# A change to a kernel

A Trainium2 kernel in raw Bass. Each change is traced through the code before it is run; then its result is given, and at the end why.

## The inputs

From the reference program:

~~~python
kernel_name = 'mk_xattn_seq_d1_seqx_r2_da25b8'
~~~

The reference program's inputs, by name, type and shape:

~~~text
x: float32 [4, 2048, 512]
ctx_1024: float32 [4, 77, 512]
mask_BxSxS2_bk1: bool [4, 2048, 77]
L0_xattn_wq: float32 [512, 512]
L0_xattn_wk: float32 [512, 512]
L0_xattn_wv: float32 [512, 512]
L0_xattn_wo: float32 [512, 512]
L0_xattn_gamma: float32 [512]
L0_xattn_beta: float32 [512]
~~~

## The kernel

This version passes the check below. Parts that the changes do not touch are left out, as marked.

~~~python
import numpy as np
import concourse.bass as bass
from concourse import mybir
from contextlib import ExitStack
P = 128
NB, LQ, D, H, HD, LK = 4, 2048, 512, 16, 32, 77
KT = D // P
T = NB * LQ // P
NBLK = T // 4
TB = LQ // P
GW = 4 * LK
PW = 2 * LK
NG = 4
HH = H // 2
KM = 64
KR = 16
VC = (0, P, 3 * LK, NB * LK)
SCALE = float(np.float32(1.0) / np.sqrt(np.float32(HD)))
EPS = 1e-5
MASKED = -3.0e38
XR = 2
NX = 3
YS = 2
STEPS = [(t, 4) for t in range(0, T - 4, 4)] + [(T - 4, 2), (T - 2, 2)]
STEP_OF = {t + r: e for e, (t, n) in enumerate(STEPS) for r in range(n)}
E = len(STEPS)
PARTS = [(1, 0), (1, 1), (0, 0), (0, 1)]
VALUES = {t: STEP_OF[t - 5] for t in range(5, T - 4, 4)}
LAG = 6
VA, VB = 3, 4
PLACE = {0: 0, 2: 1, 5: 2}
LAST = T - 8
VFIN = T - 6
XADD = T - 2
def slot(o):
    return o % 2 if o < LAST else 2 + o - LAST
def consts(o):
    return 3 * o if o < VFIN else 3 * VFIN + 2 * (o - VFIN)
def cross_attention_layernorm(nc, x, xT, ctxT, mask, wq, wk, wv, wo, gamma, beta, out):
    f32, f32r, u8 = mybir.dt.float32, mybir.dt.float32r, mybir.dt.uint8
    ALU = mybir.AluOpType
    ACT = mybir.ActivationFunctionType
    AX = mybir.AxisListType
    x_v = x.rearrange("(t p) d -> t p d", p=P)
    out_v = out.rearrange("(t p) d -> t p d", p=P)
    def w_v(w):
        return w.rearrange("(k p) n -> p k n", p=P)
    ctx = ExitStack()
    with ctx:
        def sb(name, shape, dt=f32):
            return ctx.enter_context(nc.sbuf_tensor(name, shape, dt))
        def sem(name):
            return ctx.enter_context(nc.semaphore(name))
        wqh = sb("wqh", [P, KT, D], f32r)
        wql = sb("wql", [P, KT, D], f32r)
        woh = sb("woh", [P, KT, D], f32r)
        wol = sb("wol", [P, KT, D], f32r)
        kh = sb("kh", [P, NG, NB, GW], f32r)
        kd = sb("kd", [P, NG, 2, NB, PW], f32r)
# ... lines 60 to 64 left out
        gam = sb("gam", [P, D])
        bet = sb("bet", [P, D])
        ident = sb("ident", [P, P])
        mhalf = sb("mhalf", [P, 1])
        xraw = sb("xraw", [P, NX, D])
        with ExitStack() as split:
            xh = split.enter_context(nc.sbuf_tensor("xh", [P, 2, KT, D], f32r))
            xl = split.enter_context(nc.sbuf_tensor("xl", [P, 2, KT, D], f32r))
        zt = sb("zt", [P, 4 * KT, D])
        pr = sb("pr", [P, H, LK])
        pn = sb("pn", [P, 2, 5, P])
        nm = sb("nm", [P, 2, H])
        sm = sb("sm", [P, 2, H])
        rec = sb("rec", [P, 2, H])
        ptr = sb("ptr", [P, 2, 5, D])
        st = sb("st", [P, 2 + T - LAST, 6])
        mv = sb("mv", [P, 2 + T - LAST, 2])
        rs = sb("rs", [P, 2 + T - LAST, 3])
        ql0 = sb("ql0", [P, NG, D], f32r)
        ql1 = sb("ql1", [P, NG, D], f32r)
        with ExitStack() as start:
            def early(name, shape):
                return start.enter_context(nc.sbuf_tensor(name, shape, f32))
            wk_sb = early("wk_sb", [P, KT, D])
            wq_raw = early("wq_raw", [P, KT, D])
            early("unused", [P, KT, D])
            wo_raw = early("wo_raw", [P, KT, D])
            wv_sb = early("wv_sb", [P, KT, D])
            ctx_sb = early("ctx_sb", [P, KT, NB * LK])
            vs = early("vs", [P, 3, 4, 2, 2, HD])
        qd = sb("qd", [P, NG, 2, D], f32r)
        qn = sb("qn", [P, NG, D], f32r)
        ah = sb("ah", [P, NG, D], f32r)
        al = sb("al", [P, NG, D], f32r)
        z = sb("z", [P, 2, D])
        y = sb("y", [P, YS, D])
        xres = sb("xres", [P, XR, D])
        ql = (ql0, ql1)
        kt = ptr[:, 1].rearrange("p c q -> p (c q)")[:, 0:NG * NB * PW].rearrange("p (g b k) -> p g b k", g=NG, b=NB)
        def x_of(n):
            return (xraw[:, n] if n < NX else ptr[:, 0, 4, :] if n < KT else wo_raw[:, n - KT, :] if n < 2 * KT
                    else xraw[:, (n - 2 * KT) % NX])
        def x_arrived(n):
            return (d_x[n], 16) if n < 2 * KT else (d_xt[(n - 2 * KT) % NX], 16 * ((n - 2 * KT) // NX + 1))
        def z_of(o):
            return z[:, o % 2] if o < VFIN else zt[:, o - VFIN if o < VFIN + KT else o - VFIN + KT]
        def y_of(o):
            return y[:, o % YS] if o < LAST else z_of(o)
        bank = [ctx.enter_context(nc.psum_tensor(f"bank{i}", [P, 512], f32)) for i in range(8)]
        SB, PTB, AVB, MB = bank[0:2], bank[2:4], bank[4:6], bank[6:8]
        d_k = [sem(f"d_k{k}") for k in range(KT)]
        d_wq = [sem(f"d_wq{k}") for k in range(KT)]
        d_wv, d_wo = (sem(n) for n in ("d_wv", "d_wo"))
        d_vm = [sem(f"d_vm{i}") for i in range(2)]
        d_msk, d_gb = [sem(f"d_msk{i}") for i in range(2)], sem("d_gb")
        d_x = [sem(f"d_x{n}") for n in range(2 * KT)]
        d_xt = [sem(f"d_xt{i}") for i in range(NX)]
        d_xr = [sem(f"d_xr{i}") for i in range(XR)]
        d_y = [sem(f"d_y{i}") for i in range(YS)]
        d_kd = [sem(f"d_kd{g}") for g in range(NG)]
        d_qd = [sem(f"d_qd{g}") for g in range(NG)]
        d_end, d_xe = sem("d_end"), sem("d_xe")
        p_k, p_v, p_q, p_s, p_tp, p_pv, p_o = (
            sem(n) for n in ("p_k", "p_v", "p_q", "p_s", "p_tp", "p_pv", "p_o"))
        a_w, a_k, a_v, a_xh, a_qh, a_pt, a_exp, a_ah, a_ap = (
            sem(n) for n in ("a_w", "a_k", "a_v", "a_xh", "a_qh", "a_pt", "a_exp", "a_ah", "a_ap"))
        v_z, v_w, v_k, v_pf, v_ps, v_ql, v_st, v_max, v_sum, v_rec, v_al, v_res, v_bs, v_bn, v_y = (
            sem(n) for n in ("v_z", "v_w", "v_k", "v_pf", "v_ps", "v_ql", "v_st", "v_max", "v_sum", "v_rec",
                             "v_al", "v_res", "v_bs", "v_bn", "v_y"))
        g_z, g_vz, g_id, g_xl, g_wo, g_norm, g_c, g_ap, g_y = (
            sem(n) for n in ("g_z", "g_vz", "g_id", "g_xl", "g_wo", "g_norm", "g_c", "g_ap", "g_y"))
# ... lines 136 to 146 left out
        def out_bank(o):
            return SB[o % 2] if o >= XADD else misc_bank(("o", o))
        def misc_bank(use):
            return AVB[use[1] - 2] if use in (("q", 2), ("q", 3)) else MB[place[use] % 2]
        def misc_free(pe, use):
            n = place[use] - 2
            if n < 0:
                return
            kind, i = misc[n]
            if kind == "q":
                pe.wait_ge(v_ql, i + 1)
            elif kind == "o":
                pe.wait_ge(v_res, i + 1)
            else:
                pe.wait_ge(v_al, 4 * i + 2)
        def av_bank(e, part):
            return {(1, 0): PTB[1], (1, 1): misc_bank(("v", e)), (0, 0): AVB[0], (0, 1): AVB[1]}[part]
        def columns(e):
            t, n = STEPS[e]
            return slice((t % 4) * P, (t % 4 + n) * P)
        block = ctx.enter_context(nc.Block())
        @block.sync
        def _(sp):
            for k in range(KT):
                sp.dma_start(ctx_sb[:, k, :], ctxT[:, k, :]).then_inc(d_k[k], 16)
                sp.dma_start(wk_sb[:, k, :], w_v(wk)[:, k, :]).then_inc(d_k[k], 16)
            def load_slice(n):
                if n >= 2 * KT:
                    sp.wait_ge(g_xl, n - NX + 1 if n >= 2 * KT + NX else n - 2 * KT + 1)
                sp.dma_start(x_of(n), xT[n // KT, :, n % KT, :]).then_inc(x_arrived(n)[0], 16)
            def load_res(t):
                if t >= XR:
                    sp.wait_ge(v_res, t - XR + 1)
                sp.dma_start(xres[:, t % XR], x_v[t]).then_inc(d_xr[t % XR], 16)
            def load_mask(b):
                if b >= 2:
                    sp.wait_ge(v_st, NG * TB * (b - 1))
                    sp.wait_ge(v_ps, b - 1)
                sp.dma_start(msk[:, b % 2].rearrange("p t k -> p (t k)"),
                             mask[:, b * TB * LK:(b + 1) * TB * LK]).then_inc(d_msk[b % 2], 16)
            def place_v(b):
                for i in range(3):
                    lo, hi = max(0, VC[i] - b * LK), min(LK, VC[i + 1] - b * LK)
                    n, at = min(hi, KM) - lo, lo + b * LK - VC[i]
                    if n > 0:
                        for e in range(2):
                            sp.dma_start(vm[KM * e + lo:KM * e + lo + n, b].rearrange("p s h d -> p s (h d)"),
                                         vs[at:at + n, i, :, e].rearrange("p s h d -> p s (h d)")).then_inc(d_vm[b > 0], 16)
                    if lo < hi == LK:
                        for e in range(2):
                            for s in range(4):
                                row = KM * e + KR * s + KR
                                sp.dma_start(vr[row + KM - LK:row, b, :, s % 2, :],
                                             vs[at + KM - lo:at + LK - lo, i, s, e]).then_inc(d_vm[b > 0], 16)
            def pair_k(g):
                sp.wait_ge(a_k, 4 * g + 4)
                for u in range(2):
                    sp.dma_start(kd[0:64, g, u].bitcast(f32), kh[64 * u:64 * u + 64, g, :, u * PW:(u + 1) * PW].bitcast(f32)
                                 ).then_inc(d_kd[g], 16)
                sp.wait_ge(v_k, 4 * g + 4)
                sp.dma_start(kd[64:128, g, 0].bitcast(f32), kt[0:64, g]).then_inc(d_kd[g], 16)
            def double_q(i):
                blk, m = i // 4, i % 4
                if blk >= 1:
                    sp.wait_ge(p_s, NG * (4 * blk - 1) + m + 1)
                sp.wait_ge(a_qh, i + 1)
                for u in range(2):
                    for v in range(2):
                        sp.dma_start(qd[64 * v:64 * v + 64, m, u].bitcast(f32), qn[64 * u:64 * u + 64, m].bitcast(f32)
                                     ).then_inc(d_qd[m], 16)
            for k in range(KT):
                sp.dma_start(wq_raw[:, k, :], w_v(wq)[:, k, :]).then_inc(d_wq[k], 16)
                load_slice(k)
            sp.dma_start(wv_sb[:], w_v(wv)).then_inc(d_wv, 16)
            for n in range(4, 8):
                load_slice(n)
            load_mask(0)
            sp.wait_ge(v_z, 1)
            sp.wait_ge(g_z, 1)
            pair_k(0)
            pair_k(1)
            double_q(0)
            double_q(1)
            pair_k(2)
            double_q(2)
            pair_k(3)
            double_q(3)
            for n in range(8, 11):
                load_slice(n)
            sp.wait_ge(g_xl, 2 * KT)
            sp.dma_start(wo_raw[:], w_v(wo)).then_inc(d_wo, 16)
            load_mask(1)
            sp.dma_start(gam[:], gamma.partition_broadcast(P)).then_inc(d_gb, 16)
            sp.dma_start(bet[:], beta.partition_broadcast(P)).then_inc(d_gb, 16)
            for t in range(T + LAG):
                if t % 4 == 3 and t < T - 4:
                    double_q(t + 1)
                    double_q(t + 2)
                if t >= 1 and t + 10 < 4 * NBLK:
                    load_slice(t + 10)
                if t == 0:
                    sp.wait_ge(g_vz, 1)
                if t in PLACE:
                    sp.wait_ge(a_v, PLACE[t] + 1)
                    for b in ((0,), (1, 2), (3,))[PLACE[t]]:
                        place_v(b)
                if t in (TB + 1, 2 * TB + 1):
                    load_mask(t // TB + 1)
                o = t - LAG - 2
                if 0 <= o < LAST:
                    sp.wait_ge(g_y, o + 1)
                    sp.dma_start(out_v[o], y_of(o)).then_inc(d_y[o % YS], 16)
                if t % 4 == 3 and t < T - 4:
                    double_q(t + 3)
                    double_q(t + 4)
                if t == 5:
                    sp.wait_ge(d_vm[1], 32 * 16)
                    for o in range(XR):
                        load_res(o)
                if 0 <= t - LAG < VFIN - XR:
                    load_res(t - LAG + XR)
                if t == T - 8:
# ... lines 269 to 271 left out
            for o in range(LAST, T):
                if o < VFIN:
                    sp.wait_ge(g_y, o + 1)
                else:
                    sp.wait_ge(v_y, 2 * (o - VFIN + 1))
                sp.dma_start(out_v[o], y_of(o)).then_inc(d_end, 16)
# ... lines 278 to 281 left out
        def _(pe):
            for k in range(KT):
                pe.wait_ge(d_k[k], 32)
                for g in range(NG):
                    mm = nc.tensor.matmul(bank[g][:, 0:NB * LK], wk_sb[:, k, g * P:(g + 1) * P], ctx_sb[:, k, :],
                                          start=(k == 0), stop=(k == KT - 1))
                    if k == KT - 1:
                        mm.then_inc(p_k, 1)
            def project_v(i, ks=range(KT)):
                if i == 0:
                    pe.wait_ge(d_wv, 16)
                if ks[0] == 0:
                    if i < 2:
                        pe.wait_ge(v_ql, i + 3)
                    else:
                        pe.wait_ge(a_v, 1)
                for k in ks:
                    last = nc.tensor.matmul(AVB[i % 2][0:VC[i + 1] - VC[i], :], ctx_sb[:, k, VC[i]:VC[i + 1]], wv_sb[:, k, :],
                                            start=(k == 0), stop=(k == KT - 1))
                if ks[-1] == KT - 1:
                    last.then_inc(p_v, 1)
            def project_q_slice(i, k):
                blk, m = i // 4, i % 4
                for n, (w, s) in enumerate(((wqh, xh), (wqh, xl), (wql, xh))):
                    last = nc.tensor.matmul(misc_bank(("q", i))[:], w[:, k, m * P:(m + 1) * P], s[:, blk % 2, k, :],
                                            start=(k == 0 and n == 0), stop=(k == KT - 1 and n == 2))
                if k == KT - 1:
                    last.then_inc(p_q, 1)
            def project_q(i):
                if i >= 4:
                    misc_free(pe, ("q", i))
                    pe.wait_ge(g_xl, 4 * (i // 4 + 1))
                for k in range(KT):
                    project_q_slice(i, k)
            def scores(t, groups):
                blk, r = t // 4, t % 4
                for g in groups:
                    i = NG * t + g
                    if t == 0:
                        pe.wait_ge(v_k, 4 * g + 4)
                        pe.wait_ge(d_kd[g], 48)
                    pe.wait_ge(v_ql, 4 * blk + g + 1)
                    if i >= 2:
                        pe.wait_ge(v_st, i - 1)
                    o = SB[i % 2]
                    nc.tensor.matmul(o[:, 0:GW], ql[blk % 2][:, g, r * P:(r + 1) * P], kh[:, g, t // TB, :],
                                     start=True, stop=False)
                    if r == 0:
                        pe.wait_ge(d_qd[g], 64 * (blk + 1))
                    for u in range(2):
                        last = nc.tensor.matmul(o[:, u * PW:(u + 1) * PW], qd[:, g, u, r * P:(r + 1) * P],
                                                kd[:, g, u, t // TB, :], start=False, stop=(u == 1))
                    last.then_inc(p_s, 1)
            def transpose_p(t, half, after=None):
                n = 2 * t + half
                pe.wait_ge(g_norm, n + 1)
                if n >= 1:
                    pe.wait_ge(a_pt, n)
                for s in range(4):
                    last = nc.tensor.transpose(PTB[0][:, s * P:(s + 1) * P], pn[:, half, s, :], ident[:])
                last.then_inc(p_tp, 1)
                if after is not None:
                    pe.wait_ge(v_al, 4 * after + 1)
                nc.tensor.transpose(PTB[1][:, 0:P], pn[:, half, 4, :], ident[:]).then_inc(p_tp, 1)
            def weigh_v(e):
                t, n = STEPS[e]
# ... lines 348 to 369 left out
            def add_x(t):
                pe.wait_ge(d_xe, 16 * (T - VFIN))
                pe.wait_ge(v_st, NG * T - 1 + t % 2)
                nc.tensor.matmul(out_bank(t)[:], ident[:], z_of(t), start=True, stop=False)
            def project_o(t):
# ... lines 375 to 379 left out
                if t == 0:
                    pe.wait_ge(g_wo, 2 * KT)
                    pe.wait_ge(d_vm[1], 32 * 16)
                for i, (half, gi) in enumerate(PARTS):
                    k = 2 * half + gi
                    pe.wait_ge(v_al, 4 * STEP_OF[t] + i + 1)
                    for w, s in ((ah, woh), (ah, wol), (al, woh)):
                        last = nc.tensor.matmul(o[:], w[:, k, r * P:(r + 1) * P], s[:, k, :],
                                                start=(n == 0), stop=(w is al and i == KT - 1))
                        n += 1
                last.then_inc(p_o, 1)
            for k in range(KT):
                pe.wait_ge(v_w, k + 1)
                pe.wait_ge(g_xl, k + 1)
                project_q_slice(0, k)
                project_q_slice(1, k)
            project_q(2)
            project_q(3)
            project_v(0)
            for t in range(T - 4):
                scores(t, (0, 1))
                if t == 0:
                    project_v(1)
                if t == 1:
                    pe.wait_ge(g_id, 2)
                if t == VA:
                    project_v(2, range(0, 2))
                if t == VB:
                    project_v(2, range(2, 4))
                if t % 4 == 3:
                    project_q(t + 4)
                elif t >= LAG:
                    project_o(t - LAG)
                if t in VALUES:
                    weigh_v(VALUES[t])
                    scores(t, (2, 3))
                    if t < LAG:
                        project_q(t + 4)
                    transpose_p(t - 1, 0, after=VALUES[t])
                else:
                    if t >= 1:
                        transpose_p(t - 1, 0)
                    scores(t, (2, 3))
                if t % 4 == 3:
                    if t >= LAG:
# ... lines 425 to 463 left out
        def _(act):
            def keep(dst, src):
                return nc.scalar.activation(dst, src, ACT.Copy)
            def keep_x(n):
                act.wait_ge(*x_arrived(n))
                if n // KT >= 2:
                    act.wait_ge(p_q, 4 * (n // KT - 1))
                keep(xh[:, n // KT % 2, n % KT, :], x_of(n)).then_inc(a_xh, 1)
            def keep_q(i):
                blk, m = i // 4, i % 4
                act.wait_ge(p_q, i + 1)
                if i == 0:
                    act.wait_ge(v_w, KT)
                if blk >= 1:
                    act.wait_ge(d_qd[m], 64 * blk)
                    act.wait_ge(v_ql, i - 3)
                keep(qn[:, m, :], misc_bank(("q", i))[:]).then_inc(a_qh, 1)
            def keep_pt(t, half):
                n = 2 * t + half
                cols = slice((t % 4) * P, (t % 4 + 1) * P)
                act.wait_ge(p_tp, 2 * n + 1)
                if t >= 4:
                    act.wait_ge(p_pv, 4 * STEP_OF[t // 4 * 4 - 4] + 4)
                keep(ptr[:, half, 0:4, cols], PTB[0][:].rearrange("p (c q) -> p c q", c=4))
                act.wait_ge(p_tp, 2 * n + 2)
                keep(ptr[:, half, 4, cols], PTB[1][:, 0:P]).then_inc(a_pt, 1)
            def exps(t, half):
                act.wait_ge(v_max, 2 * t + half + 1)
                for h in range(HH * half, HH * half + HH):
                    s = pr[:, h, :]
                    last = nc.scalar.activation(s, s, ACT.Exp, bias=nm[:, t % 2, h:h + 1], scale=1.0)
                last.then_inc(a_exp, 1)
            def keep_a(e):
                t, n = STEPS[e]
                if e == 0:
                    act.wait_ge(g_wo, 2 * KT)
                for i, part in enumerate(PARTS):
                    act.wait_ge(p_pv, 4 * e + i + 1)
                    if t >= 4:
                        act.wait_ge(p_o, t + n - 4)
                    keep(ah[:, 2 * part[0] + part[1], columns(e)], av_bank(e, part)[:, 0:n * P]).then_inc(a_ah, 1)
            def standardise(o):
                e = slot(o)
                act.wait_ge(g_c, consts(o) + 3)
                if YS <= o < LAST:
                    act.wait_ge(d_y[o % YS], 16 * (o // YS))
                nc.scalar.activation(y_of(o), z_of(o), ACT.Identity, bias=rs[:, e, 2:3],
                                     scale=rs[:, e, 1:2]).then_inc(a_ap, 1)
            def keep_k(g):
                act.wait_ge(p_k, g + 1)
                for j in range(4):
                    rows = slice(32 * j, 32 * j + 32)
                    nc.scalar.activation(kh[rows, g, :, j * LK:(j + 1) * LK],
                                         bank[g][rows, 0:NB * LK].rearrange("p (b k) -> p b k", b=NB), ACT.Copy,
                                         scale=SCALE).then_inc(a_k, 1)
            def keep_v(i):
                n = VC[i + 1] - VC[i]
                act.wait_ge(p_v, i + 1)
                keep(vs[0:n, i].rearrange("p s e h d -> p (s e h d)"), AVB[i % 2][0:n, :]).then_inc(a_v, 1)
            for k in range(KT):
                act.wait_ge(d_wq[k], 16)
                keep(wqh[:, k, :], wq_raw[:, k, :]).then_inc(a_w, 1)
                keep_x(k)
            act.wait_ge(v_z, 1)
            keep_k(0)
            keep_k(1)
            keep_q(0)
            keep_q(1)
            keep_k(2)
            keep_x(4)
            keep_q(2)
            keep_k(3)
            keep_x(5)
            keep_q(3)
            for n in range(6, 8):
                keep_x(n)
            keep_v(0)
            for t in range(T - 4):
                if t % 4 > 0:
                    keep_q(t + 3)
                if t >= 2:
                    keep_pt(t - 2, 1)
                if 1 <= t and t + 8 < 4 * NBLK:
                    keep_x(t + 8)
                if t > LAG:
                    standardise(t - LAG - 1)
                exps(t, 0)
                if t == 0:
                    keep_x(8)
                if t == 0:
                    keep_v(1)
                if t == VB:
                    keep_v(2)
                if t in VALUES:
                    keep_a(VALUES[t])
                if t >= 1:
                    keep_pt(t - 1, 0)
                if t % 4 == 3:
                    keep_q(t + 4)
                exps(t, 1)
            keep_pt(T - 6, 1)
            exps(T - 4, 0)
            standardise(T - 11)
            keep_pt(T - 5, 0)
            exps(T - 4, 1)
            keep_pt(T - 5, 1)
            exps(T - 3, 0)
            keep_a(E - 3)
            keep_pt(T - 4, 0)
# ... lines 573 to 585 left out
            keep_pt(T - 2, 1)
            exps(T - 1, 1)
            keep_pt(T - 1, 0)
            keep_pt(T - 1, 1)
            keep_a(E - 1)
        @block.vector
        def _(dve):
            nc.vector.memset(kh[:].bitcast(f32), 0.0).then_inc(v_z, 1)
            def low_k(g):
                for j in range(4):
                    rows = slice(32 * j, 32 * j + 32)
                    dve.wait_ge(a_k, 4 * g + j + 1)
                    nc.vector.scalar_tensor_tensor(
                        out=(kd[rows, g, 1] if j >= 2 else kt[rows, g].bitcast(f32r))[:, :, j % 2 * LK:(j % 2 + 1) * LK],
                        in0=bank[g][rows, 0:NB * LK].rearrange("p (b k) -> p b k", b=NB), scalar=SCALE,
                        in1=kh[rows, g, :, j * LK:(j + 1) * LK].bitcast(f32), op0=ALU.mult,
                        op1=ALU.subtract).then_inc(v_k, 1)
            def mask_all(b):
                ts = slice(b * TB, (b + 1) * TB)
                nc.vector.tensor_reduce(pf[:, 0], msk[:, b % 2], AX.X, ALU.min).then_inc(v_pf, 1)
                dve.wait_ge(v_pf, 2 * b + 1)
                nc.vector.tensor_scalar(pf[:, 1], pf[:, 0], MASKED, 10.0, ALU.mult, ALU.mult).then_inc(v_pf, 1)
                dve.wait_ge(v_pf, 2 * b + 2)
                nc.vector.tensor_tensor(poison[:, ts], pf[:, 1], pf[:, 1], ALU.subtract).then_inc(v_ps, 1)
            def low_q(i):
                blk, m = i // 4, i % 4
                dve.wait_ge(a_qh, i + 1)
                nc.vector.tensor_tensor(ql[blk % 2][:, m, :], misc_bank(("q", i))[:],
                                        qn[:, m, :].bitcast(f32), ALU.subtract).then_inc(v_ql, 1)
            def mask_max(t, half):
                b = t // TB
                if half == 0:
                    dve.wait_ge(d_msk[b % 2], 16 * (b // 2 + 1))
                if t >= 1:
                    dve.wait_ge(g_norm, 2 * (t - 1) + half + 1)
                for g in (2 * half, 2 * half + 1):
                    i = NG * t + g
                    dve.wait_ge(p_s, i + 1)
                    nc.vector.scalar_tensor_tensor(
                        out=pr[:, 4 * g:4 * g + 4, :],
                        in0=msk[:, b % 2, t % TB, :].unsqueeze(1).broadcast_to([P, 4, LK]), scalar=MASKED,
                        in1=SB[i % 2][:, 0:GW].rearrange("p (h k) -> p h k", h=4),
                        op0=ALU.mult, op1=ALU.add).then_inc(v_st, 1)
                dve.wait_ge(v_st, NG * t + 2 * half + 2)
                nc.vector.tensor_reduce(nm[:, t % 2, HH * half:HH * half + HH], pr[:, HH * half:HH * half + HH, :],
                                        AX.X, ALU.max, negate=True).then_inc(v_max, 1)
            def row_sums(t, half):
                hs = slice(HH * half, HH * half + HH)
                n = 2 * t + half + 1
                dve.wait_ge(a_exp, n)
                nc.vector.tensor_reduce(sm[:, t % 2, hs], pr[:, hs, :], AX.X, ALU.add).then_inc(v_sum, 1)
                dve.wait_ge(v_sum, n)
                nc.vector.reciprocal(rec[:, t % 2, hs], sm[:, t % 2, hs]).then_inc(v_rec, 1)
            def low_a(e, parts):
                n, cols = STEPS[e][1], columns(e)
                for i in parts:
                    g = 2 * PARTS[i][0] + PARTS[i][1]
                    dve.wait_ge(a_ah, 4 * e + i + 1)
                    nc.vector.tensor_tensor(al[:, g, cols], av_bank(e, PARTS[i])[:, 0:n * P],
                                            ah[:, g, cols].bitcast(f32), ALU.subtract).then_inc(v_al, 1)
            def residual(o):
                e = slot(o)
# ... lines 648 to 665 left out
            def finish_1(o):
                dve.wait_ge(v_bn, o + 1)
                nc.vector.scalar_tensor_tensor(out=y_of(o), in0=z_of(o) if o < XADD else out_bank(o)[:],
                                               scalar=mv[:, slot(o), 0:1], in1=gam[:], op0=ALU.subtract, op1=ALU.mult).then_inc(v_y, 1)
            def finish_2(o):
                dve.wait_ge(v_y, 2 * (o - VFIN) + 1)
                dve.wait_ge(g_c, consts(o) + 2)
                nc.vector.scalar_tensor_tensor(out=y_of(o), in0=y_of(o), scalar=rs[:, slot(o), 1:2], in1=bet[:],
                                               op0=ALU.mult, op1=ALU.add).then_inc(v_y, 1)
            for k in range(KT):
                dve.wait_ge(a_w, k + 1)
                nc.vector.tensor_tensor(wql[:, k, :], wq_raw[:, k, :], wqh[:, k, :].bitcast(f32),
                                        ALU.subtract).then_inc(v_w, 1)
            dve.wait_ge(g_z, 2)
            low_k(0)
            low_k(1)
            low_q(0)
            low_q(1)
            low_k(2)
            low_q(2)
            low_k(3)
            low_q(3)
            for t in range(T - 4):
                if t >= 1:
                    row_sums(t - 1, 1)
                if t in VALUES:
                    low_q(t + 3)
                mask_max(t, 0)
                if t % 4 > 0 and t not in VALUES:
                    low_q(t + 3)
                if t in VALUES:
                    if t >= LAG:
                        residual(t - LAG)
                    low_a(VALUES[t], (0, 1))
                mask_max(t, 1)
                if t % 4 == 3:
                    low_q(t + 4)
# ... lines 703 to 705 left out
                elif t >= LAG:
                    residual(t - LAG)
                if t % TB == 2:
                    mask_all(t // TB)
            row_sums(T - 5, 1)
# ... lines 711 to 749 left out
            finish_2(T - 2)
            finish_1(T - 1)
            finish_2(T - 1)
        @block.gpsimd
        def _(pool):
            nc.gpsimd.memset(kd[:].bitcast(f32), 0.0).then_inc(g_z, 1)
            nc.gpsimd.memset(kt, 0.0).then_inc(g_z, 1)
            nc.gpsimd.memset(mhalf[:], -0.5)
            nc.gpsimd.memset(ident[:], 0.0).then_inc(g_id, 1)
            pool.wait_ge(g_id, 1)
            nc.gpsimd.affine_select(out=ident[:], in_=ident[:], compare_op=ALU.not_equal, fill=1.0, base=0,
                                    pattern=[[-1, P]], channel_multiplier=1).then_inc(g_id, 1)
            nc.gpsimd.memset(vr[:], 0.0).then_inc(g_vz, 1)
            def low_x(n):
                pool.wait_ge(a_xh, n + 1)
                if n // KT >= 2:
                    pool.wait_ge(p_q, 4 * (n // KT - 1))
                nc.gpsimd.tensor_tensor(xl[:, n // KT % 2, n % KT, :], x_of(n),
                                        xh[:, n // KT % 2, n % KT, :].bitcast(f32), ALU.subtract).then_inc(g_xl, 1)
            def split_wo(k):
                pool.wait_ge(d_wo, 16)
                nc.gpsimd.tensor_copy(woh[:, k, :], wo_raw[:, k, :]).then_inc(g_wo, 1)
                pool.wait_ge(g_wo, 2 * k + 1)
                nc.gpsimd.tensor_tensor(wol[:, k, :], wo_raw[:, k, :], woh[:, k, :].bitcast(f32), ALU.subtract).then_inc(g_wo, 1)
            def normalise(t, half):
                hs = slice(HH * half, HH * half + HH)
                pool.wait_ge(v_rec, 2 * t + half + 1)
                if t >= 1:
                    pool.wait_ge(p_tp, 2 * (2 * (t - 1) + half) + 2)
                nc.gpsimd.tensor_tensor(pn[:, half, 0:4, :].rearrange("p s (e k) -> p (s e) k", e=2), pr[:, hs, 0:KM],
                                        rec[:, t % 2, hs].unsqueeze(2).broadcast_to([P, HH, KM]), ALU.mult)
                nc.gpsimd.tensor_tensor(pn[:, half, 4, :].rearrange("p (e s k) -> p s e k", e=2, s=4),
                                        pr[:, hs, LK - KR:LK].rearrange("p (s e) k -> p s e k", e=2),
                                        rec[:, t % 2, hs].rearrange("p (s e) -> p s e", e=2).unsqueeze(3)
                                        .broadcast_to([P, 4, 2, KR]), ALU.mult).then_inc(g_norm, 1)
            def deviation(o):
                e = slot(o)
                pool.wait_ge(v_ps, o // TB + 1)
                pool.wait_ge(v_bn, o + 1)
                if 2 <= o < LAST:
                    pool.wait_ge(a_ap, o - 1)
                nc.gpsimd.tensor_scalar(rs[:, e, 0:1], mv[:, e, 1:2], EPS, poison[:, o:o + 1], ALU.add,
                                        ALU.add).then_inc(g_c, 1)
                pool.wait_ge(g_c, consts(o) + 1)
                nc.gpsimd.tensor_tensor(rs[:, e, 1:2], rs[:, e, 0:1], mhalf[:], ALU.pow).then_inc(g_c, 1)
                if o < VFIN:
                    pool.wait_ge(g_c, consts(o) + 2)
                    nc.gpsimd.tensor_scalar(rs[:, e, 2:3], mv[:, e, 0:1], -1.0, rs[:, e, 1:2], ALU.mult,
                                            ALU.mult).then_inc(g_c, 1)
            def gain_and_shift(o):
                pool.wait_ge(a_ap, o + 1)
                nc.gpsimd.tensor_tensor(y_of(o), y_of(o), gam[:], ALU.mult).then_inc(g_ap, 1)
                pool.wait_ge(g_ap, o + 1)
                nc.gpsimd.tensor_tensor(y_of(o), y_of(o), bet[:], ALU.add).then_inc(g_y, 1)
            for n in range(8):
                low_x(n)
            for t in range(T - 4):
                if t > LAG:
                    deviation(t - LAG - 1)
                if t >= 1:
                    normalise(t - 1, 1)
                if t == LAG + 2:
                    pool.wait_ge(d_gb, 32)
                if t >= LAG + 2:
                    gain_and_shift(t - LAG - 2)
                if t + 8 < 4 * NBLK:
                    low_x(t + 8)
                normalise(t, 0)
                if 1 <= t <= KT:
                    split_wo(t - 1)
            deviation(T - 11)
            normalise(T - 5, 1)
            gain_and_shift(T - 12)
            normalise(T - 4, 0)
            normalise(T - 4, 1)
            gain_and_shift(T - 11)
# ... lines 826 to 845 left out
def kernel(x, ctx_1024, mask_BxSxS2_bk1, L0_xattn_wq, L0_xattn_wk, L0_xattn_wv, L0_xattn_wo,
# ... lines 847 to 862 left out
    args = [nc.dram_tensor(n, a.shape, mybir.dt.from_np(a.dtype), kind="ExternalInput").ap() for n, a in arrays.items()]
    out = nc.dram_tensor("out", [NB * LQ, D], mybir.dt.float32, kind="ExternalOutput").ap()
# ... lines 865 to 868 left out
~~~

## The check

Each version is built for the chip and then run in the instruction-level simulator with its race detector on. The run must end, and the outputs must be finite and agree with the reference within bounds. A version can fail by a data race, a semaphore race, a deadlock, NaN or inf, wrong values, a read of memory that it has not written, or a refusal by the build. The simulator fills memory that was never written with NaN and refuses most reads of bytes that still belong to an earlier tile.

## Change 1, to the kernel above

~~~diff
--- before.py
+++ after.py
@@ -27,7 +27,6 @@
 PARTS = [(1, 0), (1, 1), (0, 0), (0, 1)]
 VALUES = {t: STEP_OF[t - 5] for t in range(5, T - 4, 4)}
 LAG = 6
-VA, VB = 3, 4
 PLACE = {0: 0, 2: 1, 5: 2}
 LAST = T - 8
 VFIN = T - 6
@@ -87,8 +86,8 @@
                 return start.enter_context(nc.sbuf_tensor(name, shape, f32))
             wk_sb = early("wk_sb", [P, KT, D])
             wq_raw = early("wq_raw", [P, KT, D])
-            early("unused", [P, KT, D])
-            wo_raw = early("wo_raw", [P, KT, D])
+            early("place_qn", [P, KT, D])
+            early("place_ah", [P, KT, D])
             wv_sb = early("wv_sb", [P, KT, D])
             ctx_sb = early("ctx_sb", [P, KT, NB * LK])
             vs = early("vs", [P, 3, 4, 2, 2, HD])
@@ -100,21 +99,25 @@
         y = sb("y", [P, YS, D])
         xres = sb("xres", [P, XR, D])
         ql = (ql0, ql1)
-        kt = ptr[:, 1].rearrange("p c q -> p (c q)")[:, 0:NG * NB * PW].rearrange("p (g b k) -> p g b k", g=NG, b=NB)
+        qk = [ah] + [qn] * (NBLK - 1)
+        kt = qd[:].rearrange("p m u q -> p (m u q)")[:, 2 * NG * D - NG * NB * PW:].rearrange("p (g b k) -> p g b k", g=NG, b=NB)
         def x_of(n):
-            return (xraw[:, n] if n < NX else ptr[:, 0, 4, :] if n < KT else wo_raw[:, n - KT, :] if n < 2 * KT
+            return (xraw[:, n] if n < NX else ptr[:, 0, 4, :] if n < KT else ptr[:, 1, n - KT, :] if n < 2 * KT
                     else xraw[:, (n - 2 * KT) % NX])
         def x_arrived(n):
             return (d_x[n], 16) if n < 2 * KT else (d_xt[(n - 2 * KT) % NX], 16 * ((n - 2 * KT) // NX + 1))
         def z_of(o):
             return z[:, o % 2] if o < VFIN else zt[:, o - VFIN if o < VFIN + KT else o - VFIN + KT]
+        def wo_of(k):
+            return (gam, bet)[k % 2]
         def y_of(o):
             return y[:, o % YS] if o < LAST else z_of(o)
         bank = [ctx.enter_context(nc.psum_tensor(f"bank{i}", [P, 512], f32)) for i in range(8)]
         SB, PTB, AVB, MB = bank[0:2], bank[2:4], bank[4:6], bank[6:8]
         d_k = [sem(f"d_k{k}") for k in range(KT)]
         d_wq = [sem(f"d_wq{k}") for k in range(KT)]
-        d_wv, d_wo = (sem(n) for n in ("d_wv", "d_wo"))
+        d_wo = [sem(f"d_wo{k}") for k in range(KT)]
+        d_wv = sem("d_wv")
         d_vm = [sem(f"d_vm{i}") for i in range(2)]
         d_msk, d_gb = [sem(f"d_msk{i}") for i in range(2)], sem("d_gb")
         d_x = [sem(f"d_x{n}") for n in range(2 * KT)]
@@ -204,11 +207,13 @@
                     sp.dma_start(kd[0:64, g, u].bitcast(f32), kh[64 * u:64 * u + 64, g, :, u * PW:(u + 1) * PW].bitcast(f32)
                                  ).then_inc(d_kd[g], 16)
                 sp.wait_ge(v_k, 4 * g + 4)
-                sp.dma_start(kd[64:128, g, 0].bitcast(f32), kt[0:64, g]).then_inc(d_kd[g], 16)
+                sp.dma_start(kd[64:128, g, 0].bitcast(f32), kt[0:64, g].bitcast(f32)).then_inc(d_kd[g], 16)
             def double_q(i):
                 blk, m = i // 4, i % 4
-                if blk >= 1:
-                    sp.wait_ge(p_s, NG * (4 * blk - 1) + m + 1)
+                sp.wait_ge(p_s, NG * (4 * blk - 1) + m + 1)
+                if i == 4:
+                    for g in range(NG):
+                        sp.wait_ge(d_kd[g], 48)
                 sp.wait_ge(a_qh, i + 1)
                 for u in range(2):
                     for v in range(2):
@@ -223,21 +228,13 @@
             load_mask(0)
             sp.wait_ge(v_z, 1)
             sp.wait_ge(g_z, 1)
-            pair_k(0)
-            pair_k(1)
-            double_q(0)
-            double_q(1)
-            pair_k(2)
-            double_q(2)
-            pair_k(3)
-            double_q(3)
             for n in range(8, 11):
                 load_slice(n)
-            sp.wait_ge(g_xl, 2 * KT)
-            sp.dma_start(wo_raw[:], w_v(wo)).then_inc(d_wo, 16)
+            for g in range(NG):
+                pair_k(g)
+            for k in range(2):
+                sp.dma_start(wo_of(k)[:], w_v(wo)[:, k, :]).then_inc(d_wo[k], 16)
             load_mask(1)
-            sp.dma_start(gam[:], gamma.partition_broadcast(P)).then_inc(d_gb, 16)
-            sp.dma_start(bet[:], beta.partition_broadcast(P)).then_inc(d_gb, 16)
             for t in range(T + LAG):
                 if t % 4 == 3 and t < T - 4:
                     double_q(t + 1)
@@ -259,6 +256,13 @@
                 if t % 4 == 3 and t < T - 4:
                     double_q(t + 3)
                     double_q(t + 4)
+                if t in (2, 3):
+                    sp.wait_ge(g_wo, 2 * (t - 1))
+                    sp.dma_start(wo_of(t)[:], w_v(wo)[:, t, :]).then_inc(d_wo[t], 16)
+                if t == 7:
+                    sp.wait_ge(g_wo, 2 * KT)
+                    sp.dma_start(gam[:], gamma.partition_broadcast(P)).then_inc(d_gb, 16)
+                    sp.dma_start(bet[:], beta.partition_broadcast(P)).then_inc(d_gb, 16)
                 if t == 5:
                     sp.wait_ge(d_vm[1], 32 * 16)
                     for o in range(XR):
@@ -319,15 +323,23 @@
                     i = NG * t + g
                     if t == 0:
                         pe.wait_ge(v_k, 4 * g + 4)
-                        pe.wait_ge(d_kd[g], 48)
                     pe.wait_ge(v_ql, 4 * blk + g + 1)
                     if i >= 2:
                         pe.wait_ge(v_st, i - 1)
                     o = SB[i % 2]
                     nc.tensor.matmul(o[:, 0:GW], ql[blk % 2][:, g, r * P:(r + 1) * P], kh[:, g, t // TB, :],
                                      start=True, stop=False)
+                    if blk == 0:
+                        nc.tensor.matmul(o[:, 0:PW], qk[0][0:64, g, r * P:(r + 1) * P], kt[0:64, g, t // TB, :],
+                                         start=False, stop=False)
+                        nc.tensor.matmul(o[:, 0:GW], qk[0][:, g, r * P:(r + 1) * P], kh[:, g, t // TB, :], start=False, stop=False)
+                        nc.tensor.matmul(o[:, PW:GW], qk[0][64:128, g, r * P:(r + 1) * P], kd[64:128, g, 1, t // TB, :],
+                                         start=False, stop=True).then_inc(p_s, 1)
+                        continue
                     if r == 0:
-                        pe.wait_ge(d_qd[g], 64 * (blk + 1))
+                        pe.wait_ge(d_qd[g], 64 * blk)
+                        if blk == 1:
+                            pe.wait_ge(d_kd[g], 48)
                     for u in range(2):
                         last = nc.tensor.matmul(o[:, u * PW:(u + 1) * PW], qd[:, g, u, r * P:(r + 1) * P],
                                                 kd[:, g, u, t // TB, :], start=False, stop=(u == 1))
@@ -394,18 +406,17 @@
                 project_q_slice(0, k)
                 project_q_slice(1, k)
             project_q(2)
+            scores(0, (0, 1))
             project_q(3)
             project_v(0)
             for t in range(T - 4):
-                scores(t, (0, 1))
-                if t == 0:
-                    project_v(1)
+                if t >= 1:
+                    scores(t, (0, 1))
                 if t == 1:
                     pe.wait_ge(g_id, 2)
-                if t == VA:
-                    project_v(2, range(0, 2))
-                if t == VB:
-                    project_v(2, range(2, 4))
+                    project_v(1)
+                if t == 2:
+                    project_v(2)
                 if t % 4 == 3:
                     project_q(t + 4)
                 elif t >= LAG:
@@ -474,10 +485,11 @@
                 act.wait_ge(p_q, i + 1)
                 if i == 0:
                     act.wait_ge(v_w, KT)
-                if blk >= 1:
-                    act.wait_ge(d_qd[m], 64 * blk)
+                if blk >= 2:
                     act.wait_ge(v_ql, i - 3)
-                keep(qn[:, m, :], misc_bank(("q", i))[:]).then_inc(a_qh, 1)
+                if blk >= 2:
+                    act.wait_ge(d_qd[m], 64 * (blk - 1))
+                keep(qk[blk][:, m, :], misc_bank(("q", i))[:]).then_inc(a_qh, 1)
             def keep_pt(t, half):
                 n = 2 * t + half
                 cols = slice((t % 4) * P, (t % 4 + 1) * P)
@@ -495,8 +507,6 @@
                 last.then_inc(a_exp, 1)
             def keep_a(e):
                 t, n = STEPS[e]
-                if e == 0:
-                    act.wait_ge(g_wo, 2 * KT)
                 for i, part in enumerate(PARTS):
                     act.wait_ge(p_pv, 4 * e + i + 1)
                     if t >= 4:
@@ -534,6 +544,7 @@
             keep_q(2)
             keep_k(3)
             keep_x(5)
+            exps(0, 0)
             keep_q(3)
             for n in range(6, 8):
                 keep_x(n)
@@ -547,13 +558,12 @@
                     keep_x(t + 8)
                 if t > LAG:
                     standardise(t - LAG - 1)
-                exps(t, 0)
-                if t == 0:
+                if t >= 1:
+                    exps(t, 0)
+                else:
                     keep_x(8)
-                if t == 0:
-                    keep_v(1)
-                if t == VB:
-                    keep_v(2)
+                if 1 <= t < 3:
+                    keep_v(t)
                 if t in VALUES:
                     keep_a(VALUES[t])
                 if t >= 1:
@@ -596,7 +606,7 @@
                     rows = slice(32 * j, 32 * j + 32)
                     dve.wait_ge(a_k, 4 * g + j + 1)
                     nc.vector.scalar_tensor_tensor(
-                        out=(kd[rows, g, 1] if j >= 2 else kt[rows, g].bitcast(f32r))[:, :, j % 2 * LK:(j % 2 + 1) * LK],
+                        out=(kd[rows, g, 1] if j >= 2 else kt[rows, g])[:, :, j % 2 * LK:(j % 2 + 1) * LK],
                         in0=bank[g][rows, 0:NB * LK].rearrange("p (b k) -> p b k", b=NB), scalar=SCALE,
                         in1=kh[rows, g, :, j * LK:(j + 1) * LK].bitcast(f32), op0=ALU.mult,
                         op1=ALU.subtract).then_inc(v_k, 1)
@@ -611,7 +621,7 @@
                 blk, m = i // 4, i % 4
                 dve.wait_ge(a_qh, i + 1)
                 nc.vector.tensor_tensor(ql[blk % 2][:, m, :], misc_bank(("q", i))[:],
-                                        qn[:, m, :].bitcast(f32), ALU.subtract).then_inc(v_ql, 1)
+                                        qk[blk][:, m, :].bitcast(f32), ALU.subtract).then_inc(v_ql, 1)
             def mask_max(t, half):
                 b = t // TB
                 if half == 0:
@@ -683,6 +693,7 @@
             low_q(1)
             low_k(2)
             low_q(2)
+            mask_max(0, 0)
             low_k(3)
             low_q(3)
             for t in range(T - 4):
@@ -690,7 +701,8 @@
                     row_sums(t - 1, 1)
                 if t in VALUES:
                     low_q(t + 3)
-                mask_max(t, 0)
+                if t >= 1:
+                    mask_max(t, 0)
                 if t % 4 > 0 and t not in VALUES:
                     low_q(t + 3)
                 if t in VALUES:
@@ -753,7 +765,6 @@
         @block.gpsimd
         def _(pool):
             nc.gpsimd.memset(kd[:].bitcast(f32), 0.0).then_inc(g_z, 1)
-            nc.gpsimd.memset(kt, 0.0).then_inc(g_z, 1)
             nc.gpsimd.memset(mhalf[:], -0.5)
             nc.gpsimd.memset(ident[:], 0.0).then_inc(g_id, 1)
             pool.wait_ge(g_id, 1)
@@ -767,10 +778,10 @@
                 nc.gpsimd.tensor_tensor(xl[:, n // KT % 2, n % KT, :], x_of(n),
                                         xh[:, n // KT % 2, n % KT, :].bitcast(f32), ALU.subtract).then_inc(g_xl, 1)
             def split_wo(k):
-                pool.wait_ge(d_wo, 16)
-                nc.gpsimd.tensor_copy(woh[:, k, :], wo_raw[:, k, :]).then_inc(g_wo, 1)
+                pool.wait_ge(d_wo[k], 16)
+                nc.gpsimd.tensor_copy(woh[:, k, :], wo_of(k)[:]).then_inc(g_wo, 1)
                 pool.wait_ge(g_wo, 2 * k + 1)
-                nc.gpsimd.tensor_tensor(wol[:, k, :], wo_raw[:, k, :], woh[:, k, :].bitcast(f32), ALU.subtract).then_inc(g_wo, 1)
+                nc.gpsimd.tensor_tensor(wol[:, k, :], wo_of(k)[:], woh[:, k, :].bitcast(f32), ALU.subtract).then_inc(g_wo, 1)
             def normalise(t, half):
                 hs = slice(HH * half, HH * half + HH)
                 pool.wait_ge(v_rec, 2 * t + half + 1)
@@ -801,7 +812,12 @@
                 nc.gpsimd.tensor_tensor(y_of(o), y_of(o), gam[:], ALU.mult).then_inc(g_ap, 1)
                 pool.wait_ge(g_ap, o + 1)
                 nc.gpsimd.tensor_tensor(y_of(o), y_of(o), bet[:], ALU.add).then_inc(g_y, 1)
-            for n in range(8):
+            for n in range(4):
+                low_x(n)
+            pool.wait_ge(v_w, KT)
+            pool.wait_ge(p_k, NG)
+            nc.gpsimd.memset(kt.bitcast(f32), 0.0).then_inc(g_z, 1)
+            for n in range(4, 8):
                 low_x(n)
             for t in range(T - 4):
                 if t > LAG:
~~~

### Trace

**1. The diff, hunk by hunk.**
- `VA, VB` are removed.
- The early tensors `unused` and `wo_raw` become `place_qn` and `place_ah`, with the same shapes.
- `qk = [ah] + [qn]*15` is new. `kt` moves from `ptr[:, 1]` into the tail of `qd`. `x_of(4..7)` moves to `ptr[:, 1, 0..3]`. `wo_of(k)` is `gam` or `bet`. `d_wo` becomes four semaphores.
- `pair_k` gets a bitcast. `double_q` runs from i=4 only and waits on `d_kd` at i=4.
- SP: slices 8–10 load before `pair_k`. `wo` loads by k. `gamma` and `beta` load at t=7.
- `scores` has a four-matmul path for blk 0 and a new `d_qd` count, and its `d_kd` wait moves to blk 1.
- PE: `scores(0,(0,1))` precedes `project_q(3)`. `project_v(1)` and `project_v(2)` run at t=1 and t=2.
- ACT: `keep_q` writes `qk[blk]` and loses its blk-1 waits. `keep_a` loses `g_wo`. `exps(0,0)` moves early, and `keep_v(t)` runs at t=1,2.
- DVE: `low_k` output dtype, `low_q` reads `qk`, early `mask_max(0,0)`.
- Pool: the `kt` memset moves after `low_x(3)`, and `split_wo` reads `wo_of`.

**2. Overlay of early tensors.** The names `place_qn` and `place_ah` point to stack-order reuse after `start` closes. In fp32 elements per partition, that gives:
- `qd` (4096) over `wk_sb` and `wq_raw`.
- `qn` and `ah` over the two placeholders.
- `al` over `wv_sb`.
- `z` and part of `y` over `ctx_sb` (1232).
- The rest of `y` and part of `xres` over `vs` (1536).

`kt` holds 4·4·154 = 2464 elements from offset 1632. It covers the tail of `wk_sb` and all of `wq_raw`.

**3. Does the `kt` memset meet the earlier readers?** `pool.wait_ge(p_k, NG)` covers PE's reads of `wk_sb`. `pool.wait_ge(v_w, KT)` covers DVE's reads of `wq_raw`, and each of those followed `a_w`, which covers ACT's reads. DVE's `wait_ge(g_z, 2)` precedes `low_k(0)`. The count reaches 2 only with both memsets. Pool's path to the memset needs `a_xh` ≥ 4 and `v_w` ≥ 4, neither of which depends on `low_k`, so no cycle forms.

**4. Readers of `kt` against the first `qd` writes.** PE reads `kt` for t=0..3. `double_q(4)` writes `qd[:, 0]`, elements 0..1023, after `p_s` ≥ 13, and that range lies below 1632. `double_q(5)` writes 1024..2047 after `p_s` ≥ 14. It overlaps `kt` group 0 (1632..2247), last read at i=12. `double_q(6)` writes 2048..3071 after `p_s` ≥ 15, against groups 0–2 (group 2 is 2864..3479, last read at i=14). `double_q(7)` waits for 16. `pair_k`'s DMA reads are covered by `d_kd[g]` ≥ 48, which is the full three DMAs.

**5. Blk-0 matmuls.** The first has `start=True` over columns 0:308, and the other three add into written columns.
- `kt[0:64]` carries heads j=0,1, with zeros off the block from the memset.
- `kd[64:128, g, 1]` carries j=2,3 from `low_k`, over the `kd` memset.
- `pair_k` writes `kd[0:64]` and `kd[64:128, g, 0]`, which are disjoint from that read.
- The sum is ql·kh + qh·kh + qh·kl.

All operands are f32r, and each pair starts on the same partition. The Trainium skill, page "PSUM — Partial Sum Buffer", warns about two row tiles of one tiling mode writing one bank together. Here rows 0:64 and rows 64:128 are separated by a full 128-row matmul and write disjoint columns. Disjoint columns alone do not remove a collision on the chip, so this remains a residual risk.

**6. SB banks at the early `scores`.** `SB` is bank 0 and bank 1, which held K groups 0 and 1. For g=0 PE waits `v_k` ≥ 4, and for g=1 `v_k` ≥ 8. `low_k` follows `a_k`, so both readers are finished. The bank-2 and bank-3 readers finish before the transposes, since `scores(0,(2,3))` waits `v_k` ≥ 16.

**7. Cycle in the prologue?**
- `scores(0,(0,1))` needs `v_ql` ≥ 2, which comes from `keep_q(1)`.
- `mask_max(0,0)` needs `p_s` ≥ 2 and `d_msk[0]`, which SP issues with no prior wait.
- ACT reaches `exps(0,0)` after `keep_k(3)` and `keep_x(5)`. `low_q(2)` needs only `keep_q(2)`.
- `keep_q(3)` needs `project_q(3)`, which has no wait.
- `project_v(0)` needs `v_ql` ≥ 3.

Every wait has its producer earlier in the chain.

**8. `project_v` and `keep_v` moved.**
- `project_v(1)` writes bank 5 after `v_ql` ≥ 4.
- `project_v(2)` writes bank 4 after `a_v` ≥ 1.
- `keep_v(1)` at ACT t=1 follows `keep_q(4)` and `exps(1,0)`, which need `scores(1,(0,1))`, issued before `project_v(1)`.
- `project_q(4)` must be issued in PE's t=0 trip. That line is left out, and the diff does not touch it.
- SP's `PLACE` waits for `a_v` 1, 2, 3 at t=0, 2, 5. ACT at t=2 needs slice 10, already issued, and at t=3 slice 11 from SP t=1, so nothing blocks.

**9. `ah` as storage for block-0 q.** `keep_q(0..3)` writes it first, and no DMA now targets those bytes. Its readers are `low_q(0..3)` and the scores for t ≤ 3. `keep_a(0)` at t=5 waits on `p_pv`, incremented by PE matmuls issued after those scores. The Trainium skill, page "TensorE: Matmul & The Clock Gate", states that matmuls complete in program order. PE also waited `v_ql` ≥ 4 before them. ACT's own earlier writes are covered through `a_qh`. The removed `g_wo` wait guarded `wo_raw` under `ah`, which is gone.

**10. `qn` and `d_qd` counts.** `keep_q(4..7)` are the first writes to `qn`. Each `double_q` adds 64. For blk 1 PE waits for 64, and for blk 15 it waits for 960, which is 15 calls. `keep_q` at blk 2 waits 64, the blk-1 reads, plus `v_ql` ≥ i−3. The next increments on `d_qd[m]` wait for `a_qh` ≥ i+1 and for `p_s`, so both waiters have passed.

**11. x slices 4–7 in `ptr[:, 1, 0..3]`.** Before, `kt` lay there. The first overwrite is `keep_pt(0,1)` at ACT t=2, after `p_tp` ≥ 3. That transpose waited `g_norm` ≥ 2. Pool increments `g_norm` after `low_x(4..7)` in its own stream. PE also waited `g_xl` ≥ 8 in `project_q(4)`, and that wait orders the reads explicitly. Slices 8–10 keep their `g_xl` ≥ 1..3 waits.

**12. `gam` and `bet` as staging for `wo`.** `w_v(wo)[:, k, :]` is [128, 512], matching both tensors.
- SP t=2 waits `g_wo` ≥ 2, meaning k=0 has read `gam`. SP t=3 waits `g_wo` ≥ 4, meaning k=1 has read `bet`.
- SP t=7 waits for 8. Pool waits `d_gb` ≥ 32 at t=8, before `gain_and_shift(0)`.

Is there a cycle at SP t=3? There `double_q(6)` and `double_q(7)` need `p_s` ≥ 16 before `wo[3]` is issued.
- Pool needs `wo[3]` only at the end of its t=4 trip, after `normalise(4,0)`.
- `wo[2]` is issued at SP t=2 and needed at the end of Pool t=3.
- PE's scores for t=3 need `v_st`, which needs `g_norm` from t=2.
- `keep_q(7)` follows `project_q(7)` at PE t=3.

The chain resolves. `project_o(0)` keeps `g_wo` ≥ 8.

**13. Weighing.** No printed line leads to a fault. The riskiest new access is `double_q(5..7)` overwriting `kt` inside `qd`, closed by `sp.wait_ge(p_s, NG * (4 * blk - 1) + m + 1)` and the `d_kd` waits. The remaining risks are the two 64-row matmuls into one bank and the unprinted parts of the PE loop, `weigh_v`, `residual` and `project_o`. The forecast is a pass.

Verdict before the run: it passes the check (chance of passing: 69 in 100).

### Result

The version failed with a data race.

~~~text
PsumBankConflict: PSUM bank conflict (core 0): PE WRITE(bank0) and the earlier PE WRITE(bank0) both use PSUM bank 0, partitions 0-31, and nothing orders them: the earlier instruction is PE instruction #54 and engine PE is only synchronized with PE instructions through #37. PSUM collision: two Tensor Engine matmuls from different row tiles (stationary operands at SBUF partitions 0 and 64, tiling mode 64x128) write the same PSUM bank quadrant (partitions 0-127 and 0-127) without ordering. The PE array runs different row tiles of one tiling mode concurrently; on trn2 this is NRT error 1004 (PSUM_COLLISION) at 4 or more fp32 columns per matmul and silently wrong sums at 1-2 columns.
Prior Instruction I-956 :  PE Matmult out=[dt.float32@bank0_set:[[512, 128], [1, 154]]] in=[dt.float32r@qd_set+1632:[[4096, 64], [1, 154]], dt.float32r@ah_set:[[2048, 64], [1, 128]]] start_tensor_calc=False stop_tensor_calc=False tile_size=(64, 128) tile_position=(0, 0) 
Current Instruction I-958 :  PE Matmult out=[dt.float32@bank0_set+154:[[512, 128], [1, 154]]] in=[dt.float32r@kd_set+316008:[[4928, 64], [1, 154]], dt.float32r@ah_set+131072:[[2048, 64], [1, 128]]] start_tensor_calc=False stop_tensor_calc=True tile_size=(64, 128) tile_position=(64, 0)  update:S[p_s]++1
~~~

## Trying a fix

Step 5 named it: I-956 (`qk[0][0:64]` with `kt[0:64]`) and I-958 (`qk[0][64:128]` with `kd[64:128, g, 1]`) are row tiles 0 and 64 writing bank 0. For the checker, the full-row matmul between does not order them. The repair can remove one tile; `kt` rows 64:128 are already zero.

~~~diff
--- before.py
+++ after.py
@@ -331,5 +331,5 @@
                                      start=True, stop=False)
                     if blk == 0:
-                        nc.tensor.matmul(o[:, 0:PW], qk[0][0:64, g, r * P:(r + 1) * P], kt[0:64, g, t // TB, :],
+                        nc.tensor.matmul(o[:, 0:PW], qk[0][:, g, r * P:(r + 1) * P], kt[:, g, t // TB, :],
                                          start=False, stop=False)
                         nc.tensor.matmul(o[:, 0:GW], qk[0][:, g, r * P:(r + 1) * P], kh[:, g, t // TB, :], start=False, stop=False)
~~~

The `kt` matmul becomes full-row, so row tile 64 is the only partial tile of block 0 in the SB banks. Rows 64:128 of `kt` stay zero from the memset, which `g_z` and `v_k` order before PE, and the `p_s` waits of `double_q` cover the wider read. The sum is unchanged. The main risk is a fault hidden behind this early stop, for instance in a left-out line. Chance of passing: 82 in 100.

The patched version passed the check.

The run confirms that with one 64-row tile left the check passes and the values still agree; the patched version was not run on a chip. The patch cures the fault: no two row tiles are left in the block-0 path. It adds no wait and keeps every part of the change, giving up only the 64-row form of the `kt` matmul. The other moved loads and steps passed together and were not tested singly.

## Why change 1 failed

The rule that decides the case is in the Trainium skill, page "PSUM — Partial Sum Buffer": different row tiles may not access one bank at the same time, and software must synchronise them. Queue order on PE is not enough. Before the change, `scores` used only 128-row operands, so every matmul into `SB` spanned the whole height of the array and no two row tiles met.

On a chip, the page gives error 1004 at 4 or more fp32 columns when such writes overlap, and these write 154. Whether the intervening 128-row matmul would prevent the overlap was not run.

The trace in hindsight. Step 5 found the pair and cited the rule, then discounted it: "Here rows 0:64 and rows 64:128 are separated by a full 128-row matmul and write disjoint columns." It conceded that disjoint columns are no protection. It still assumed, without support, that an intervening matmul orders two row tiles. The printed block has no `wait_ge` between the two, and the cited page demands software synchronisation.

Step 13 then said "No printed line leads to a fault" and ranked the `kt` overwrite as the riskiest access. The two row tiles depend on no timing between engines, and the first `scores` call already issues them.

Step 4 holds. The same waits cover the wider read of `kt` in the patched version, which passed.

To carry over. When a change adds matmuls whose operands are partition slices starting at different rows, such as `0:64` and `64:128`, check whether they are different row tiles of one tiling mode that write the same PSUM bank and quadrant. If they do, order the second after the first with a wait or an explicit drain, or remove one of the two row tiles, as the patch does here. Disjoint columns do not separate them, and the checker does not accept an intervening full-height matmul as an order.
